# A change to a kernel

A Trainium2 kernel in raw Bass. Each change is traced through the code before it is run; then its result is given, and at the end why.

## The inputs

From the reference program:

~~~python
kernel_name = 'mk_hybrid_d1_jaxref_r8_67a14b'
~~~

The reference program's inputs, by name, type and shape:

~~~text
L0_attn_a_x: float32 [2, 2048, 128]
L0_attn_a_norm_w: float32 [128]
L0_attn_a_in_proj_w: float32 [772, 128]
L0_attn_a_conv_w: float32 [256, 4]
L0_attn_a_conv_b: float32 [256]
L0_attn_a_A_log: float32 [4]
L0_attn_a_D: float32 [4]
L0_attn_a_dt_bias: float32 [4]
L0_attn_a_out_proj_w: float32 [128, 256]
L0_attn_b_Wq: float32 [128, 128]
L0_attn_b_Wk: float32 [128, 128]
L0_attn_b_Wv: float32 [128, 128]
L0_attn_b_Wo: float32 [128, 128]
L0_ffn_norm_g: float32 [128]
L0_ffn_norm_b: float32 [128]
L0_ffn_slot_g: float32 [128]
L0_ffn_slot_b: float32 [128]
L0_ffn_scale: float32 [1]
L0_ffn_slot_embeds: float32 [16, 64, 128]
L0_ffn_Wg: float32 [16, 128, 256]
L0_ffn_bg: float32 [16, 256]
L0_ffn_Wu: float32 [16, 128, 256]
L0_ffn_bu: float32 [16, 256]
L0_ffn_Wd: float32 [16, 256, 128]
L0_ffn_bd: float32 [16, 128]
~~~

## The kernel

This version passes the check below. Parts that the changes do not touch are left out, as marked.

~~~python
import concourse.bass as bass
from concourse import mybir
from contextlib import ExitStack
F32 = mybir.dt.float32
F16 = mybir.dt.float16
ACT = mybir.ActivationFunctionType
ALU = mybir.AluOpType
AX = mybir.AxisListType
P = 128
BATCH, SEQ, DM = 2, 2048, 128
TILES = SEQ // P
NT = BATCH * TILES
LN_EPS, RMS_EPS, ATT_EPS = 1e-5, 1e-6, 1e-8
CH = 256
NH, HD = 4, 64
TAPS = 4
PROJ = 2 * CH + 2 * P
NE, SLOTS, FF = 16, 64, 256
NS = NE * SLOTS
EW = 3 * FF
SB = NS // P
AH, AD = 16, 8
AE = AD + 1
def wait(eng, sem, value):
    if isinstance(value, int) and value <= 0:
        return
    eng.wait_ge(sem, value)
# ... lines 28 to 30 left out
def periods(eng, plan, steps):
# ... lines 32 to 36 left out
    end = (steps - 2 - max(aheads)) // 2 + 1
    for i in range(-max(aheads), 4):
        body(0, i)
    with eng.Fori(2, end) as r:
        body(r, 0)
# ... lines 42 to 47 stand in the diff
    with ExitStack() as ctx:
        def sb(name, shape, dt=F32):
            return ctx.enter_context(nc.sbuf_tensor(name, shape, dt))
        def sem(name):
# ... lines 52 to 57 stand in the diff
        b_nat = sb("b_nat", [NE, 2, FF])
        bd_nat = sb("bd_nat", [NE, DM])
        se_st = sb("se_st", [P, SB, 6])
        se_half = sb("se_half", [P, 4, SB])
        se_v, se_sd, se_y, se_t = (sb(f"se_{w}", [P, 1, SB]) for w in ("v", "sd", "y", "t"))
        se_mean, se_scale = sb("se_mean", [P, SB]), sb("se_scale", [P, SB])
        cols = sb("cols", [P, 8])
        se32 = sb("se32", [P, NS])
        dskip = sb("dskip", [P, 2])
        tb = [ctx.enter_context(nc.psum_tensor(f"prep_ps{i}", [P, 512], F32)) for i in range(8)]
# ... lines 68 to 73 left out
        se_dve = sem("se_dve")
        se_root = sem("se_root")
        se_var = sem("se_var")
        se_scaled = sem("se_scaled")
        tr_done = sem("tr_done")
# ... lines 79 to 88 stand in the diff
            jobs.append((wa_nat[:, k, :], P, c.wqkvT[:, k * P:(k + 1) * P], "copy"))
        jobs.append((wa_nat[:, 3, :], P, c.waoT[:, :], "copy"))
        for which, dst in ((0, c.bgT), (1, c.buT)):
            for k in range(2):
                jobs.append((b_nat[:, which, k * P:(k + 1) * P], NE, dst[:, k, :], "copy"))
        jobs.append((bd_nat[:, :], NE, c.bdT[:, :], "copy"))
        for j in range(SB):
            jobs.append((se_nat[:, j, :], P, se32[:, j * P:(j + 1) * P], "slot"))
        first_se = len(jobs) - SB
        xf = c.x[:, :, :, :].rearrange("p b t d -> p (b t) d")
        block = ctx.enter_context(nc.Block(no_gpsimd_drain=True))
        @block.sync
        def _(sp):
            sp.dma_start(wp_nat[:, :, :], c.in_proj_w[0:PROJ, :].rearrange("(k p) d -> p k d", p=P)).then_inc(w_in, 16)
            sp.dma_start(wdt_nat[:, :], c.in_proj_w[PROJ:PROJ + NH, :]).then_inc(w_in, 16)
# ... lines 104 to 111 left out
            sp.dma_start(c.alog[:, :], c.A_log.rearrange("(a h) -> a h", a=1).broadcast_to([P, NH])).then_inc(cols_in, 16)
            sp.dma_start(c.dtb[:, :], c.dt_bias.rearrange("(a h) -> a h", a=1).broadcast_to([P, NH])).then_inc(cols_in, 16)
# ... lines 114 to 118 left out
        def _(act):
            act.dma_start(se_nat[:, :, :], c.slot_embeds.rearrange("e s d -> (e s) d")
                          .rearrange("(j p) d -> p j d", p=P)).then_inc(se_in, 16)
            for k, v in enumerate((c.norm_w, c.slot_g, c.slot_b)):
                act.dma_start(cols[:, k:k + 1], v.rearrange("(p a) -> p a", a=1)).then_inc(cols_in, 16)
            act.dma_start(cols[:, 3:4], c.scale.rearrange("(p a) -> p a", a=1).broadcast_to([P, 1])).then_inc(cols_in, 16)
# ... lines 125 to 130 left out
            for n, (src, rows, dst, how) in enumerate(jobs):
# ... lines 132 to 134 left out
                ps = tb[n % 8][:, 0:rows]
                if how == "norm":
                    nc.scalar.activation(dst, ps, ACT.Copy, scale=cols[:, 0:1]).then_inc(ev_act, 1)
                elif how == "slot":
                    nc.scalar.activation(dst, ps, ACT.Identity, scale=cols[:, 4:5], bias=cols[:, 5:6]).then_inc(ev_act, 1)
                elif how == "half":
                    nc.scalar.activation(dst, ps, ACT.Copy, scale=0.5).then_inc(ev_act, 1)
# ... lines 142 to 147 stand in the diff
            for b in range(BATCH):
                pool.dma_start(c.x[:, b, :, :], c.x_dram[b].rearrange("(t p) d -> p t d", p=P)).then_inc(x_in, 16)
            nc.gpsimd.memset(c.ident[:, :], 0.0).then_inc(masks_zero, 1)
            nc.gpsimd.memset(c.ones[:, :], 1.0).then_inc(masks_zero, 1)
            nc.gpsimd.memset(c.mask_blk[:, :, :], 1.0).then_inc(masks_zero, 1)
# ... lines 153 to 166 left out
            nc.gpsimd.tensor_tensor(c.sel[:, :], se32[:, :], c.seh[:, :], ALU.subtract).then_inc(se_lo, 1)
            pool.wait_ge(se_lo, 1)
        @block.vector
        def _(dve):
# ... lines 171 to 179 left out
            for j in range(SB):
                nc.vector.tensor_scalar(se_nat[:, j, :], se_nat[:, j, :], se_mean[:, j:j + 1], se_scale[:, j:j + 1],
                                        ALU.subtract, ALU.mult).then_inc(se_scaled, 1)
            dve.wait_ge(cols_in, 16 * 12)
            nc.vector.tensor_scalar(cols[:, 4:6], cols[:, 1:3], cols[:, 3:4], None, ALU.mult).then_inc(se_dve, 1)
            dve.wait_ge(se_dve, 9)
            nc.vector.tensor_scalar(c.dcol[:, :], dskip[:, :], 0.5, None, ALU.mult)
            dve.wait_ge(x_in, 16 * BATCH)
            with dve.Fori(0, NT // 8) as r:
# ... lines 189 to 194 stand in the diff
            pe.wait_ge(w_in, 16 * 10)
            for n, (src, rows, dst, how) in enumerate(jobs):
                if n >= 8:
                    m = n - 8
# ... lines 199 to 201 left out
                nc.tensor.transpose(tb[n % 8][:, 0:rows], src, c.ident[0:rows, 0:rows]).then_inc(tr_done, 1)
def variance(nc, dve, st, tmp, mean, sem, n):
    nc.vector.tensor_tensor(tmp[:, 0, :], st[:, :, 1], st[:, :, 4], ALU.add)
    nc.vector.tensor_tensor(tmp[:, 2, :], st[:, :, 2], st[:, :, 5], ALU.add)
    chain(dve, sem, nc.vector.tensor_tensor(tmp[:, 1, :], st[:, :, 1], st[:, :, 4], ALU.subtract), n + 1)
    nc.vector.tensor_scalar(mean, tmp[:, 0, :], 0.5, None, ALU.mult)
    chain(dve, sem, nc.vector.scalar_tensor_tensor(out=tmp[:, 1, :], in0=tmp[:, 1, :], scalar=0.25,
                                                   in1=tmp[:, 1, :], op0=ALU.mult, op1=ALU.mult), n + 2)
    chain(dve, sem, nc.vector.scalar_tensor_tensor(out=tmp[:, 3, :], in0=tmp[:, 2, :], scalar=1.0 / DM,
                                                   in1=tmp[:, 1, :], op0=ALU.mult, op1=ALU.add), n + 3)
def inverse_root(nc, dve, v, sd, y, t, outs, sem, n):
    chain(dve, sem, nc.vector.reciprocal(y, sd), n + 1)
    chain(dve, sem, nc.vector.tensor_tensor(t, y, y, ALU.mult), n + 2)
    chain(dve, sem, nc.vector.scalar_tensor_tensor(out=t, in0=t, scalar=-0.5, in1=v, op0=ALU.mult, op1=ALU.mult), n + 3)
    for out, k in outs:
        last = nc.vector.scalar_tensor_tensor(out=out, in0=t[:, k, :], scalar=1.5, in1=y[:, k, :],
                                              op0=ALU.add, op1=ALU.mult)
    return last
def row_scales(nc, c, name, norms):
    with ExitStack() as ctx:
        n = len(norms)
        half = ctx.enter_context(nc.sbuf_tensor(f"{name}_half", [P, 4, NT], F32))
        v, sd, y, t = (ctx.enter_context(nc.sbuf_tensor(f"{name}_{w}", [P, n, NT], F32)) for w in ("v", "sd", "y", "t"))
# ... lines 225 to 229 left out
        def _(dve):
            variance(nc, dve, c.st, half, c.mean[:, :], step, 0)
            for k, (out, a, b) in enumerate(norms):
                last = nc.vector.tensor_scalar(v[:, k, :], half[:, 3, :], a, b, ALU.mult, ALU.add)
# ... lines 234 to 241 left out
def moe_normalise(nc, c, name, xh, xT):
    with ExitStack() as ctx:
        def sem(what):
            return nc.alloc_semaphore(f"{name}_{what}")
        G = 4
        xn = ctx.enter_context(nc.sbuf_tensor(f"{name}_xn", [P, 2, G, DM], F32))
        xa = ctx.enter_context(nc.sbuf_tensor(f"{name}_xa", [P, 2, G * P], F32))
        ps = [ctx.enter_context(nc.psum_tensor(f"{name}_nps{i}", [P, G * P], F32)) for i in range(2)]
        xn_ready, xn_hi, xn_split = sem("xn_ready"), sem("xn_hi"), sem("xn_split")
        transposed, affine, xa_split = sem("transposed"), sem("affine"), sem("xa_split")
        xf = c.x[:, :, :, :].rearrange("p b t d -> p (b t) d")
        block = ctx.enter_context(nc.Block(no_gpsimd_drain=True))
        NG = NT // G
        @block.vector
        def _(dve):
            def normalise(g, pp):
                wait(dve, transposed, g - 1)
                wait(dve, xn_split, g - 1)
                for q in range(G):
                    t = bass.ds(g * G + q, 1)
                    last = nc.vector.tensor_scalar(xn[:, pp, q, :], xf[:, t, :], c.mean[:, t], c.s[:, t],
                                                   ALU.subtract, ALU.mult)
                last.then_inc(xn_ready, 1)
            def low(g, pp):
                dve.wait_ge(affine, g + 1)
                cols = bass.ds(g * (G * P), G * P)
                nc.vector.tensor_tensor(xT[:, 1, cols], xa[:, pp, :], xT[:, 0, cols], ALU.subtract).then_inc(xa_split, 1)
# ... lines 269 to 278 left out
        def _(pool):
            def low(g, pp):
                pool.wait_ge(xn_hi, g + 1)
                t = bass.ds(g * G, G)
                nc.gpsimd.tensor_tensor(xh[:, t, 1, :], xn[:, pp, :, :], xh[:, t, 0, :], ALU.subtract)\
                    .then_inc(xn_split, 1)
# ... lines 285 to 288 left out
            pool.wait_ge(xn_split, NG)
        @block.tensor
        def _(pe):
            def transpose(g, pp):
                pe.wait_ge(xn_ready, g + 1)
# ... lines 294 to 304 left out
        def _(act):
            def apply(g, pp):
                act.wait_ge(xn_ready, g + 1)
                nc.scalar.copy(xh[:, bass.ds(g * G, G), 0, :], xn[:, pp, :, :]).then_inc(xn_hi, 1)
# ... lines 309 to 320 left out
def moe_dispatch(nc, c, name, xh, xT, sT):
    with ExitStack() as ctx:
        def sem(what):
            return nc.alloc_semaphore(f"{name}_{what}")
        NK = SEQ // 512
# ... lines 326 to 338 left out
        SL = [ctx.enter_context(nc.psum_tensor(f"{name}_S{i}", [P, 512], F32)) for i in range(2)]
# ... lines 340 to 350 left out
        def _(pe):
            def logit(r, q, banks=range(NK)):
                i, j, b = step(r, q)
                jj = bass.ds(j * P, P)
                for k in banks:
                    wait(pe, exped, 4 * i - 3 + k)
                    cols = slice(b * SEQ + k * 512, b * SEQ + (k + 1) * 512)
# ... lines 358 to 361 left out
            def transpose(r, q, g):
# ... lines 363 to 365 left out
                for k in range(4):
                    col = (4 * g + k) * P
                    last = nc.tensor.transpose(TB[g % 2][:, k, :], e32[:, b, col:col + P], c.ident[:, :])
                last.then_inc(transposed, 1)
            def collect(r, q, g):
# ... lines 371 to 374 left out
                for k in range(4):
                    t = b * TILES + 4 * g + k
                    first, final = g == 0 and k == 0, g == NK - 1 and k == 3
# ... lines 378 to 416 left out
        def _(dve):
# ... lines 418 to 425 left out
            def low(r, q, g):
                i, j, b = step(r, q)
                dve.wait_ge(hi_ready, 4 * i + g + 1)
                nc.vector.tensor_tensor(el[:, g, :, :], TB[g % 2][:, :, :], eh[:, g, :, :], ALU.subtract)\
                    .then_inc(lo_ready, 1)
# ... lines 431 to 435 left out
            def normalise(r, q):
# ... lines 437 to 440 left out
                nc.vector.scalar_tensor_tensor(out=slots[:, b, :], in0=SL[b][:, 0:P], scalar=rs[:, b, 1:2],
                                               in1=part[:, :], op0=ALU.mult, op1=ALU.add).then_inc(slots_ready, 1)
# ... lines 443 to 464 left out
        def _(act):
# ... lines 466 to 473 left out
            def high(r, q, g):
                i, j, b = step(r, q)
                act.wait_ge(transposed, 4 * i + g + 1)
                wait(act, summed, 4 * i + g - 3)
                nc.scalar.copy(eh[:, g, :, :], TB[g % 2][:, :, :]).then_inc(hi_ready, 1)
            def affine(r, q):
# ... lines 480 to 482 left out
                ps = SL[b][:, 2 * P:3 * P]
                nc.scalar.activation(aff[:, b, :], ps, ACT.Identity, scale=c.gcol[:, 0:1], bias=c.bcol[:, 0:1])
                nc.scalar.activation(sT[:, bass.ds(j, 1), 0, b, :], ps, ACT.Identity,
                                     scale=c.gcol[:, 0:1], bias=c.bcol[:, 0:1]).then_inc(slots_out, 1)
            def body(r, q, first=False, final=False):
                def ahead(k):
                    if not final:
                        exponential(r, q + 1, k)
                high(r, q, 0)
                high(r, q, 1)
                ahead(0)
                ahead(1)
                high(r, q, 2)
                ahead(2)
                high(r, q, 3)
                if not first:
# ... lines 499 to 502 left out
            body(0, 0, first=True)
# ... lines 504 to 508 left out
            body(SB - 1, 1, final=True)
            affine(SB - 1, 1)
        @block.gpsimd
        def _(pool):
            def low(r, q):
                i, j, b = step(r, q)
                pool.wait_ge(slots_out, i + 1)
                nc.gpsimd.tensor_tensor(sT[:, bass.ds(j, 1), 1, b, :], aff[:, b, :].unsqueeze(1),
                                        sT[:, bass.ds(j, 1), 0, b, :], ALU.subtract).then_inc(slots_low, 1)
            with pool.Fori(0, SB) as r:
                low(r, 0)
                low(r, 1)
            pool.wait_ge(slots_low, STEPS)
def moe_experts(nc, c, name, sT, eo):
    with ExitStack() as ctx:
        def sem(what):
            return nc.alloc_semaphore(f"{name}_{what}")
        def sb(what, shape, dt=F32):
            return ctx.enter_context(nc.sbuf_tensor(f"{name}_{what}", shape, dt))
        def pb(what):
            return ctx.enter_context(nc.psum_tensor(f"{name}_{what}", [P, 512], F32))
        FB = FF // P
        gate, hid = sb("gate", [P, 2, 2, FB, P]), sb("hid", [P, 2, 2, FB, P])
        hh, hl = sb("hh", [P, 2, 2, FB, P], F16), sb("hl", [P, 2, 2, FB, P], F16)
        oT = sb("oT", [P, 2, BATCH, P])
        HB = [[pb(f"H{pj}{e2}").ap().rearrange("p (w k s) -> p w k s", w=2, k=FB) for e2 in range(2)]
              for pj in range(2)]
        DB = [pb(f"D{pj}").ap()[:, 0:2 * P].rearrange("p (e s) -> p e s", e=2) for pj in range(2)]
# ... lines 537 to 547 left out
                body(2 * r + 1, 1)
                body(2 * r + 2, 0)
            body(SB - 1, 1)
            body(SB, 0)
        def exists(j, ahead):
# ... lines 553 to 563 stand in the diff
                e = 2 * j + e2
                wait(pe, hid_ready, e - 3)
# ... lines 566 to 572 stand in the diff
                pe.wait_ge(hid_lo, e + 1)
# ... lines 574 to 580 stand in the diff
                pe.wait_ge(biased, j + 1)
                wait(pe, out_lo, j - 1)
                for b in range(BATCH):
                    last = nc.tensor.transpose(OB[pj][:, b, :], oT[:, pj, b, :], c.ident[:, :])
                last.then_inc(out_transposed, 1)
# ... lines 586 to 596 left out
        def _(act):
            def gelu(j, pj, e2):
                e = 2 * j + e2
                act.wait_ge(up_done, e + 1)
                wait(act, hid_ready, e - 3)
                for k in range(FB):
                    last = nc.scalar.activation(gate[:, pj, e2, k, :], HB[pj][e2][:, 0, k, :], ACT.Gelu,
                                                bias=c.bgT[:, k, bass.ds(e, 1)])
                last.then_inc(gate_ready, 1)
            def high(j, pj, e2):
                e = 2 * j + e2
                act.wait_ge(hid_ready, e + 1)
                wait(act, down_done, e - 3)
                nc.scalar.copy(hh[:, pj, e2, :, :], hid[:, pj, e2, :, :]).then_inc(hid_hi, 1)
            def out_high(j, pj):
                act.wait_ge(out_transposed, j + 1)
                nc.scalar.copy(eo[:, :, bass.ds(j, 1), 0, :], OB[pj][:, :, :]).then_inc(out_hi, 1)
            def body(j, pj):
# ... lines 615 to 619 left out
                if exists(j, 1):
                    high(j + 1, 1 - pj, 0)
                    high(j + 1, 1 - pj, 1)
            periods(act, body)
        @block.gpsimd
        def _(pool):
            def low(j, pj, e2):
                e = 2 * j + e2
                pool.wait_ge(hid_hi, e + 1)
                wait(pool, down_done, e - 3)
                nc.gpsimd.tensor_tensor(hl[:, pj, e2, :, :], hid[:, pj, e2, :, :], hh[:, pj, e2, :, :], ALU.subtract)\
                    .then_inc(hid_lo, 1)
            def body(j, pj):
                if exists(j, 1):
                    low(j + 1, 1 - pj, 0)
                    low(j + 1, 1 - pj, 1)
# ... lines 636 to 638 left out
        def _(dve):
            def hidden(j, pj, e2):
                e = 2 * j + e2
                dve.wait_ge(gate_ready, e + 1)
                wait(dve, hid_lo, e - 3)
                for k in range(FB):
                    last = nc.vector.scalar_tensor_tensor(out=hid[:, pj, e2, k, :], in0=HB[pj][e2][:, 1, k, :],
                                                          scalar=c.buT[:, k, bass.ds(e, 1)], in1=gate[:, pj, e2, k, :],
                                                          op0=ALU.add, op1=ALU.mult)
# ... lines 648 to 671 left out
def moe_combine(nc, c, name, xT, eo, store):
    with ExitStack() as ctx:
        def sem(what):
            return nc.alloc_semaphore(f"{name}_{what}")
        NK = NS // 512
# ... lines 677 to 694 left out
        def _(pe):
            def logit(r, q):
                i, t, b = step(r, q)
                wait(pe, exped, i - 1)
                tok = bass.ds(b * SEQ + t * P, P)
# ... lines 700 to 705 left out
            def transpose(r, q):
                i, t, b = step(r, q)
                pe.wait_ge(exped, i + 1)
                for g in range(2):
                    wait(pe, lo_ready, 2 * i + g - 1)
                    for k in range(4):
                        col = (4 * g + k) * P
# ... lines 713 to 727 left out
        def _(dve):
# ... lines 729 to 733 left out
            def low(g):
                def piece(r, q):
                    i, t, b = step(r, q)
                    dve.wait_ge(hi_ready, 2 * i + g + 1)
                    sl = slice(4 * g, 4 * g + 4)
                    nc.vector.tensor_tensor(el[:, b, sl, :], TB[g][:, :, :], eh[:, b, sl, :], ALU.subtract)\
                        .then_inc(lo_ready, 1)
                return piece
# ... lines 742 to 747 left out
            def add(r, q):
                i, t, b = step(r, q)
                dve.wait_ge(part_ready, i + 1)
                xt = c.x[:, b, bass.ds(t, 1), :]
                nc.vector.scalar_tensor_tensor(out=xt, in0=OB[b][:, 0:P], scalar=rs[:, b, 1:2], in1=xt,
                                               op0=ALU.mult, op1=ALU.add).then_inc(main_added, 1)
# ... lines 754 to 757 left out
            plan = ((peak, 1), (add, -2), (inverse, 0), (low(0), 0), (low(1), 0))
# ... lines 759 to 761 left out
            def add(r, q):
                i, t, b = step(r, q)
                pool.wait_ge(main_added, i + 1)
                xt = c.x[:, b, bass.ds(t, 1), :].rearrange("p a d -> p (a d)")
                nc.gpsimd.tensor_tensor(xt, xt, part[:, b, :], ALU.add).then_inc(x_ready, 1)
# ... lines 767 to 769 left out
        def _(act):
# ... lines 771 to 777 left out
            def high(g):
                def piece(r, q):
                    i, t, b = step(r, q)
                    act.wait_ge(transposed, 2 * i + g + 1)
                    wait(act, summed, i - 1)
                    nc.scalar.copy(eh[:, b, 4 * g:4 * g + 4, :], TB[g][:, :, :]).then_inc(hi_ready, 1)
                return piece
# ... lines 785 to 791 left out
            periods(act, ((partial, -2), (high(0), 0), (high(1), 0), (exponential, 1)), STEPS)
# ... lines 793 to 813 left out
def moe(nc, c, name, store=False):
    row_scales(nc, c, f"{name}_rows", [(c.s, 1 + LN_EPS, LN_EPS * LN_EPS)])
    with ExitStack() as ctx:
        xT = ctx.enter_context(nc.sbuf_tensor(f"{name}_xT", [P, 2, BATCH * SEQ], F16))
        sT = ctx.enter_context(nc.sbuf_tensor(f"{name}_sT", [P, SB, 2, BATCH, P], F16))
        eo = ctx.enter_context(nc.sbuf_tensor(f"{name}_eo", [P, BATCH, SB, 2, DM], F16))
        with ExitStack() as tokens:
            xh = tokens.enter_context(nc.sbuf_tensor(f"{name}_xh", [P, NT, 2, DM], F16))
            moe_normalise(nc, c, f"{name}_norm", xh, xT)
            moe_dispatch(nc, c, f"{name}_disp", xh, xT, sT)
        moe_experts(nc, c, f"{name}_exp", sT, eo)
        moe_combine(nc, c, f"{name}_comb", xT, eo, store)
def ssm_inputs(nc, c, name, xT, dt_half, a, ecum, etot):
    with ExitStack() as ctx:
        def sem(what):
            return nc.alloc_semaphore(f"{name}_{what}")
# ... lines 830 to 836 stand in the diff
        ps = [ctx.enter_context(nc.psum_tensor(f"{name}_ps{i}", [P, G * P], F32)) for i in range(2)]
# ... lines 838 to 844 stand in the diff
        dts = DT[:, 0:NT * NH].rearrange("p (t h) -> p t h", h=NH)
        block = ctx.enter_context(nc.Block(no_gpsimd_drain=True))
        @block.vector
        def _(dve):
            def normalise(g, pp):
                wait(dve, transposed, g - 1)
                for q in range(G):
                    t = bass.ds(g * G + q, 1)
# ... lines 853 to 882 stand in the diff
            nc.vector.scalar_tensor_tensor(out=neg[:, :, :], in0=raw[:, :, :], scalar=-1.0, in1=raw[:, :, :],
                                           op0=ALU.mult, op1=ALU.min).then_inc(neg_ready, 1)
            dve.wait_ge(act_step, 2)
            chain(dve, dve_step, nc.vector.tensor_scalar(up[:, :, :], ex[:, :, :], 1.0, None, ALU.add), 2)
            nc.vector.reciprocal(rc[:, :, :], up[:, :, :]).then_inc(neg_ready, 1)
            chain(dve, dve_step, nc.vector.tensor_scalar(neg[:, :, :], up[:, :, :], -1.0, None, ALU.add), 3)
            chain(dve, dve_step, nc.vector.tensor_tensor(ex[:, :, :], ex[:, :, :], neg[:, :, :], ALU.subtract), 4)
            chain(dve, dve_step, nc.vector.tensor_tensor(ex[:, :, :], ex[:, :, :], rc[:, :, :], ALU.mult), 5)
# ... lines 891 to 894 left out
            nc.vector.tensor_scalar(dt_half[:, :, :], raw[:, :, :], 0.5, None, ALU.mult)
            nc.vector.scalar_tensor_tensor(out=a[:, :, :], in0=raw[:, :, :], scalar=-1.0,
                                           in1=ea[:, :].unsqueeze(1).broadcast_to([P, NT, NH]),
                                           op0=ALU.mult, op1=ALU.mult).then_inc(a_ready, 1)
        @block.tensor
# ... lines 900 to 948 stand in the diff
            act.wait_ge(neg_ready, 2)
            nc.scalar.activation(lg[:, :, :], up[:, :, :], ACT.Ln).then_inc(act_step, 1)
            act.wait_ge(sums_done, 1)
            nc.scalar.activation(ecum[:, :, :].rearrange("p t h -> p (t h)"), CU[:, 0:P], ACT.Exp)
            nc.scalar.activation(etot[:, :, :].rearrange("p t h -> p (t h)"), CU[:, P:2 * P], ACT.Exp)
def ssm_scan(nc, c, name, xT, dt_half, a, ecum, etot):
    with ExitStack() as ctx:
        def sem(what):
            return nc.alloc_semaphore(f"{name}_{what}")
        def sb(what, shape):
            return ctx.enter_context(nc.sbuf_tensor(f"{name}_{what}", shape, F32))
# ... lines 960 to 965 left out
        am, dd = sb("am", [P, BATCH, NH, P]), sb("dd", [P, BATCH, NH, P])
        gm, pr = sb("gm", [P, BATCH, P]), sb("pr", [P, BATCH, NH, P])
        xt, xw = sb("xt", [P, BATCH, NH, HD]), sb("xw", [P, BATCH, NH, HD])
        bt = sb("bt", [P, 2, BATCH, P])
        st = sb("st", [P, BATCH, NH, HD])
        yo, y = sb("yo", [P, BATCH, NH, HD]), sb("y", [P, BATCH, CH])
        gd, gt = sb("gd", [P, 2, BATCH, P]), sb("gt", [P, 2, BATCH, P])
        ew = sb("ew", [P, 2, EW])
        def pb(what, shape):
            return ctx.enter_context(nc.psum_tensor(f"{name}_{what}", shape, F32))
        ZB, XB, CB = pb("ZB", [P, 2, BATCH, P]), pb("XB", [P, 2, BATCH, P]), pb("CB", [P, 2, BATCH, P])
        DB = [pb("DB0", [P, NH, P]), pb("DB1", [P, NH, P])]
# ... lines 978 to 987 left out
        yo_ready, y_ready, st_step, st_ready = sem("yo_ready"), sem("y_ready"), sem("st_step"), sem("st_ready")
        gd_ready, gt_ready = sem("gd_ready"), sem("gt_ready")
        am_ready, pr_ready = sem("am_ready"), sem("pr_ready")
        zeroed, from_state_done = sem("zeroed"), sem("from_state_done")
# ... lines 992 to 998 stand in the diff
        block = ctx.enter_context(nc.Block(no_gpsimd_drain=True))
        def at(r, q):
            return 2 * r + q, q % 2
        @block.tensor
        def _(pe):
            def project(bank, col, frees, done):
                def piece(r, q):
# ... lines 1006 to 1015 stand in the diff
                k, pp = at(r, q)
                pe.wait_ge(am_ready, k + 1)
                wait(pe, dd_ready, k)
                for b in range(BATCH):
                    last = nc.tensor.matmul(DB[b][:, :, :], c.after[:, :], am[:, b, :, :], start=True, stop=True)
# ... lines 1021 to 1048 left out
            def within(r, q):
# ... lines 1050 to 1053 left out
                for b in range(BATCH):
                    for h in range(NH):
                        col = b * CH + h * HD
                        last = nc.tensor.matmul(YB[:, col:col + HD], pr[:, b, h, :], xt[:, b, h, :], start=True, stop=True)
# ... lines 1058 to 1074 left out
            def project_out(r, q):
                k, pp = at(r, q)
                pe.wait_ge(gt_ready, k + 1)
                for b in range(BATCH):
                    for n in range(2):
                        last = nc.tensor.matmul(YB[:, b * P:(b + 1) * P], gt[:, n, b, :], c.woutT[:, n, :],
# ... lines 1081 to 1083 left out
            periods(pe, ((x_transpose, 0), (project_out, -1), (project(XB, CH, (xs_ready,), x_proj), 2),
                         (from_state, 0), (decay, 1), (within, 0), (products, 1), (increment, 0), (y_transpose, 0),
                         (project(ZB, 0, (zg_ready,), z_proj), 2),
                         (project(CB, 2 * CH, (bc_ready, gm_ready, bt_ready), bc_proj), 2)), K)
        @block.scalar
        def _(act):
# ... lines 1090 to 1103 left out
            def bc_copy(r, q):
# ... lines 1105 to 1107 left out
                nc.scalar.copy(bc[:, pp, :, :, :], CB[:, :, :, :]).then_inc(bc_ready, 1)
# ... lines 1109 to 1113 left out
            def state_part(r, q):
# ... lines 1115 to 1117 left out
                for b in range(BATCH):
                    for h in range(NH):
                        col = b * CH + h * HD
# ... lines 1121 to 1135 left out
            def b_copy(r, q):
# ... lines 1137 to 1139 left out
                nc.scalar.copy(bt[:, pp, :, :].rearrange("p b n -> p (b n)"), CBf[:, 2 * P:4 * P]).then_inc(bt_ready, 1)
            def high_weights(r, q):
                e, pp = at(r, q)
                act.wait_ge(ew_in[pp], 24 * (e - pp) + 48)
                nc.scalar.copy(c.ewh[:, bass.ds(e, 1), :], ew[:, pp, :].unsqueeze(1)).then_inc(ew_hi, 1)
# ... lines 1145 to 1148 left out
        def _(pool):
            def decays(r, q):
# ... lines 1151 to 1154 left out
                nc.gpsimd.tensor_tensor(am[:, :, :, :], upto, each, ALU.mult).then_inc(am_ready, 1)
# ... lines 1156 to 1177 left out
            def low_weights(r, q):
                e, pp = at(r, q)
                pool.wait_ge(ew_hi, e + 1)
                nc.gpsimd.tensor_tensor(c.ewl[:, bass.ds(e, 1), :], ew[:, pp, :].unsqueeze(1),
                                        c.ewh[:, bass.ds(e, 1), :], ALU.subtract).then_inc(ew_split, 1)
# ... lines 1183 to 1204 left out
        def _(dve):
            def flat(v):
                return v.rearrange("p n b t -> p (n b t)")
            def weighted_x(r, q):
# ... lines 1209 to 1212 left out
                nc.vector.tensor_tensor(
                    xt[:, :, :, :], TB[:, :].rearrange("p (b h e) -> p b h e", b=BATCH, h=NH),
                    of_tile(dt_half, k).unsqueeze(3).broadcast_to([P, BATCH, NH, HD]), ALU.mult).then_inc(xt_ready, 1)
# ... lines 1216 to 1226 left out
            def taps(r, q):
                k, pp = at(r, q)
                dve.wait_ge(tap_ready, k + 1)
                for tap in range(1, TAPS):
                    for n in range(2):
                        last = nc.vector.scalar_tensor_tensor(
                            out=cv[:, n, :, :], in0=xs[:, pp, n, :, tap:tap + P], scalar=c.convw[:, n, tap:tap + 1],
                            in1=cv[:, n, :, :], op0=ALU.mult, op1=ALU.add)
# ... lines 1235 to 1237 left out
            def z_gate(r, q):
                k, pp = at(r, q)
                dve.wait_ge(zt_ready, k + 1)
                nc.vector.scalar_tensor_tensor(out=flat(zg[:, pp, :, :, :]), in0=flat(zt[:, :, :, :]), scalar=1.0,
                                               in1=flat(ZB[:, :, :, :]), op0=ALU.add, op1=ALU.mult).then_inc(zg_ready, 1)
            def x_gate(r, q):
# ... lines 1244 to 1246 left out
                nc.vector.scalar_tensor_tensor(out=flat(xg[:, pp, :, :, :]), in0=flat(th[:, :, :, :]), scalar=1.0,
                                               in1=flat(cv[:, :, :, :]), op0=ALU.add, op1=ALU.mult).then_inc(xg_ready, 1)
            def causal(r, q):
# ... lines 1250 to 1252 left out
                nc.vector.tensor_tensor(gm[:, :, :], CBf[:, 0:BATCH * P].rearrange("p (b t) -> p b t", b=BATCH),
                                        c.upto[:, :].unsqueeze(1).broadcast_to([P, BATCH, P]), ALU.mult)\
# ... lines 1255 to 1269 left out
            def gate(r, q):
                k, pp = at(r, q)
                dve.wait_ge(yT_done, k + 1)
                for n in range(2):
                    last = nc.vector.scalar_tensor_tensor(
                        out=gd[:, n, :, :].rearrange("p b t -> p (b t)"),
                        in0=xg[:, pp, n, :, :].rearrange("p b t -> p (b t)"), scalar=c.dcol[:, n:n + 1],
                        in1=YB[:, n * BATCH * P:(n + 1) * BATCH * P], op0=ALU.mult, op1=ALU.add)
                chain(dve, gd_ready, last, k + 1)
                wait(dve, out_done, k)
                nc.vector.tensor_tensor(gt[:, :, :, :], gd[:, :, :, :], zg[:, pp, :, :, :], ALU.mult)\
                    .then_inc(gt_ready, 1)
            dve.wait_ge(zeroed, 2)
            periods(dve, ((weighted_x, 0), (residual, -1), (taps, 1), (z_gate, 1), (x_gate, 1), (add_up, 0),
                          (causal, 1), (update, 0), (gate, 0), (stats, -1)), K)
# ... lines 1285 to 1293 stand in the diff
def linear_attention(nc, c):
    row_scales(nc, c, "att_rows", [(c.r1, 1.0, LN_EPS)])
    with ExitStack() as ctx:
        def sem(what):
            return nc.alloc_semaphore(f"att_{what}")
        def sb(what, shape):
            return ctx.enter_context(nc.sbuf_tensor(f"att_{what}", shape, F32))
        KV = AH * AE * AD
        HE = AH * AE
        HEADS = ((0, 6), (6, 11), (11, 16))
        PARTS = len(HEADS)
        shift = sb("shift", [P, NT])
        xn, xT = sb("xn", [P, 2, DM]), sb("xT", [P, 2, P])
        ex, qk = sb("ex", [P, 2, 2 * DM]), sb("qk", [P, 2, 2 * DM])
        neg = sb("neg", [P, 2 * DM])
        vx, kv = sb("vx", [P, 2, AH, AE]), sb("kv", [P, 2, KV])
        qT, st = sb("qT", [P, 2, P]), sb("st", [P, BATCH, HE])
        w, half = sb("w", [P, 2, HE, AD]), sb("half", [P, 2, HE, AD // 2])
# ... lines 1312 to 1314 left out
        o, oT = sb("o", [P, 2, DM]), sb("oT", [P, 2, P])
        def pb(what):
            return ctx.enter_context(nc.psum_tensor(f"att_{what}", [P, 512], F32))
# ... lines 1318 to 1321 left out
        xn_ready, x_transposed, xT_ready, qkv_done = sem("xn_ready"), sem("x_transposed"), sem("xT_ready"), sem("qkv_done")
# ... lines 1323 to 1335 left out
        def _(pe):
            def x_transpose(r, q):
                i, t, b = at(r, q)
                pe.wait_ge(xn_ready, i + 1)
                wait(pe, xT_ready, i)
                nc.tensor.transpose(XB[:, 0:P], xn[:, b, :], c.ident[:, :]).then_inc(x_transposed, 1)
            def project(r, q):
                i, t, b = at(r, q)
                pe.wait_ge(xT_ready, i + 1)
                wait(pe, qk_ready, i)
                nc.tensor.matmul(QB[:, 0:3 * DM], xT[:, b, :], c.wqkvT[:, :], start=True, stop=True)\
                    .then_inc(qkv_done, 1)
            def q_transpose(r, q):
# ... lines 1349 to 1351 left out
                nc.tensor.transpose(QT[:, 0:P], qk[:, b, 0:DM], c.ident[:, :]).then_inc(q_transposed, 1)
            def increment(r, q):
# ... lines 1354 to 1356 left out
                nc.tensor.matmul(SB_[:, 0:HE], qk[:, b, DM:2 * DM], vx[:, b, :, :], start=True, stop=True)\
# ... lines 1358 to 1387 left out
        def _(act):
            def normalise(r, q):
# ... lines 1390 to 1392 left out
                nc.scalar.activation(xn[:, b, :], c.x[:, b, bass.ds(t, 1), :].rearrange("p a d -> p (a d)"),
                                     ACT.Identity, scale=c.r1[:, tt], bias=shift[:, tt]).then_inc(xn_ready, 1)
            def o_copy(r, q):
# ... lines 1396 to 1398 left out
                nc.scalar.copy(oT[:, b, :], OB[:, 0:P]).then_inc(oT_ready, 1)
            def x_copy(r, q):
# ... lines 1401 to 1403 left out
                nc.scalar.copy(xT[:, b, :], XB[:, 0:P]).then_inc(xT_ready, 1)
            def q_copy(r, q):
# ... lines 1406 to 1408 left out
                nc.scalar.copy(qT[:, b, :], QT[:, 0:P]).then_inc(qT_ready, 1)
# ... lines 1410 to 1419 left out
            def inter_copy(r, q):
# ... lines 1421 to 1423 left out
                nc.scalar.copy(inter[:, b, :], INTER).then_inc(inter_ready, 1)
# ... lines 1425 to 1456 left out
        def _(dve):
            def features(r, q):
# ... lines 1459 to 1465 left out
                nc.vector.scalar_tensor_tensor(out=qk[:, b, :], in0=QB[:, 0:2 * DM], scalar=0.0, in1=ex[:, b, :],
                                               op0=ALU.max, op1=ALU.add).then_inc(qk_ready, 1)
            def read(r, q):
                i, t, b = at(r, q)
                wait(dve, folded, i - 1)
                for n, (lo, hi) in enumerate(HEADS):
# ... lines 1472 to 1474 left out
                    nc.vector.tensor_tensor(
                        w[:, b, lo * AE:hi * AE, :].rearrange("p (h e) d -> p h e d", e=AE),
                        CUM[n][:, 0:(hi - lo) * AE * AD].rearrange("p (h e d) -> p h e d", e=AE, d=AD),
                        qb, ALU.mult).then_inc(w_ready, 1)
            def reduce(r, q):
# ... lines 1480 to 1482 left out
                nc.vector.tensor_reduce(own[:, :, :].rearrange("p h e -> p (h e)"), half[:, b, :, :], AX.X, ALU.add)\
# ... lines 1484 to 1497 left out
            def output(r, q):
# ... lines 1499 to 1501 left out
                nc.vector.tensor_tensor(o[:, b, :].rearrange("p (h e) -> p h e", e=AD), num[:, :, 0:AD],
                                        rden[:, :].unsqueeze(2).broadcast_to([P, AH, AD]), ALU.mult).then_inc(o_ready, 1)
            def mask_increment(r, q):
# ... lines 1505 to 1507 left out
                nc.vector.tensor_tensor(inc[:, :], SB_[:, 0:HE], c.mask_blk[:, :, :].rearrange("p h e -> p (h e)"),
                                        ALU.mult).then_inc(inc_masked, 1)
# ... lines 1510 to 1518 left out
            nc.vector.scalar_tensor_tensor(out=shift[:, :], in0=c.mean[:, :], scalar=-1.0, in1=c.r1[:, :],
                                           op0=ALU.mult, op1=ALU.mult).then_inc(shift_ready, 1)
# ... lines 1521 to 1524 left out
def build(nc, c, stages):
    with ExitStack() as ctx:
        def sb(name, shape, dt=F32):
            return ctx.enter_context(nc.sbuf_tensor(name, shape, dt))
        c.x = sb("x_res", [P, BATCH, TILES, DM])
        c.ident, c.ones = sb("ident", [P, P]), sb("ones", [P, P])
# ... lines 1531 to 1537 stand in the diff
        c.ewh, c.ewl = sb("ewh", [P, NE, EW], F16), sb("ewl", [P, NE, EW], F16)
        c.gcol, c.bcol = sb("gcol", [P, 1]), sb("bcol", [P, 1])
        c.convw, c.convb, c.dcol = sb("convw", [P, 2, TAPS]), sb("convb", [P, 2]), sb("dcol", [P, 2])
        c.alog, c.dtb = sb("alog", [P, NH]), sb("dtb", [P, NH])
        c.mean, c.r1, c.s = sb("mean", [P, NT]), sb("r1", [P, NT]), sb("s", [P, NT])
# ... lines 1543 to 1553 left out
def kernel(**inputs):
# ... lines 1555 to 1561 left out
    for name, short in NAMES.items():
        a = _np.ascontiguousarray(inputs[name])
        arrays[f"in_{short}"] = a
        args[short] = nc.dram_tensor(f"in_{short}", a.shape, _mybir.dt.from_np(a.dtype), kind="ExternalInput").ap()
    core.__dict__.update(args)
    core.out_dram = nc.dram_tensor("out", (BATCH, SEQ, DM), _mybir.dt.float32, kind="ExternalOutput").ap()
# ... lines 1568 to 1570 left out
~~~

## The check

Each version is built for the chip and then run in the instruction-level simulator with its race detector on. The run must end, and the outputs must be finite and agree with the reference within bounds. A version can fail by a data race, a semaphore race, a deadlock, NaN or inf, wrong values, a read of memory that it has not written, or a refusal by the build. The simulator fills memory that was never written with NaN and refuses most reads of bytes that still belong to an earlier tile. The race detector takes semaphore waits and drains, with what follows from them, as order. Queue order serves between TensorE's matmuls and transposes, except in the row-tile case below; on another engine it does not order a compute instruction's write after an earlier compute instruction's read, whatever the distance. It also counts as data races, when nothing orders them, two engines on one PSUM bank and 32-partition quadrant, reads included; two matmuls from different row tiles of one tiling mode into one bank and quadrant; and two Pool instructions in which different Q7 cores both read or both write the same 16 partitions, the cores being counted from each operand's start partition. A wait on an engine's compute instruction covers its earlier compute instructions. Most reads of SBUF or PSUM bytes last written under another tensor's name are refused, padding included.

## Change 1, to the kernel above

~~~diff
--- before.py
+++ after.py
@@ -42,6 +42,11 @@
         body(r, 1)
     for i in range(2 * end, steps - min(aheads)):
         body(0, i)
+def split_product(nc, out, left, right, first=True, final=True):
+    (lh, ll), (rh, rl) = left, right
+    nc.tensor.matmul(out, lh, rh, start=first, stop=False)
+    nc.tensor.matmul(out, lh, rl, start=False, stop=False)
+    return nc.tensor.matmul(out, ll, rh, start=False, stop=final)
 class Core:
     pass
 def prepare(nc, c):
@@ -52,6 +57,7 @@
             return nc.alloc_semaphore(name)
         wp_nat = sb("wp_nat", [P, PROJ // P, DM])
         wdt_nat = sb("wdt_nat", [NH, DM])
+        wpT = sb("wpT", [P, PROJ + NH])
         wout_nat = sb("wout_nat", [DM, CH])
         wa_nat = sb("wa_nat", [P, 4, DM])
         se_nat = sb("se_nat", [P, SB, DM])
@@ -79,10 +85,11 @@
         ev_act = sem("ev_act")
         se_hi = sem("se_hi")
         se_lo = sem("se_lo")
+        wp_hi = sem("wp_hi")
         jobs = []
         for k in range(PROJ // P):
-            jobs.append((wp_nat[:, k, :], P, c.wpT[:, k * P:(k + 1) * P], "norm"))
-        jobs.append((wdt_nat[:, :], NH, c.wpT[:, PROJ:PROJ + NH], "norm"))
+            jobs.append((wp_nat[:, k, :], P, wpT[:, k * P:(k + 1) * P], "norm"))
+        jobs.append((wdt_nat[:, :], NH, wpT[:, PROJ:PROJ + NH], "norm"))
         for k in range(2):
             jobs.append((wout_nat[:, k * P:(k + 1) * P], P, c.woutT[:, k, :], "half"))
         for k in range(3):
@@ -142,6 +149,7 @@
                 else:
                     nc.scalar.copy(dst, ps).then_inc(ev_act, 1)
             act.wait_ge(ev_act, len(jobs))
+            nc.scalar.copy(c.wph[:, :], wpT[:, :]).then_inc(wp_hi, 1)
             nc.scalar.copy(c.seh[:, :], se32[:, :]).then_inc(se_hi, 1)
         @block.gpsimd
         def _(pool):
@@ -189,6 +197,8 @@
                 for q in range(8):
                     t = bass.ds(8 * r + q, 1)
                     nc.vector.bn_stats(c.st[:, t, :], xf[:, t, :])
+            dve.wait_ge(wp_hi, 1)
+            nc.vector.tensor_tensor(c.wpl[:, :], wpT[:, :], c.wph[:, :], ALU.subtract)
         @block.tensor
         def _(pe):
             pe.wait_ge(masks_ready, 1)
@@ -553,11 +563,6 @@
             return not isinstance(j, int) or 0 <= j + ahead < SB
         @block.tensor
         def _(pe):
-            def split_product(out, whole_w, whole_x, first, final):
-                (wh, wl), (xh, xl) = whole_w, whole_x
-                nc.tensor.matmul(out, wh, xh, start=first, stop=False)
-                nc.tensor.matmul(out, wh, xl, start=False, stop=False)
-                return nc.tensor.matmul(out, wl, xh, start=False, stop=final)
             def weights(e, col):
                 return [w[:, bass.ds(e, 1), col:col + P].rearrange("p a m -> p (a m)") for w in (c.ewh, c.ewl)]
             def up(j, pj, e2):
@@ -566,7 +571,7 @@
                 rows = [sT[:, bass.ds(j, 1), half, :, e2 * SLOTS:(e2 + 1) * SLOTS] for half in range(2)]
                 for which in range(2):
                     for k in range(FB):
-                        last = split_product(HB[pj][e2][:, which, k, :], weights(e, which * FF + k * P), rows, True, True)
+                        last = split_product(nc, HB[pj][e2][:, which, k, :], weights(e, which * FF + k * P), rows)
                 last.then_inc(up_done, 1)
             def down(j, pj, e2):
                 e = 2 * j + e2
@@ -574,7 +579,7 @@
                 if e2 == 0:
                     wait(pe, biased, j - 1)
                 for k in range(FB):
-                    last = split_product(DB[pj][:, e2, :], weights(e, 2 * FF + k * P),
+                    last = split_product(nc, DB[pj][:, e2, :], weights(e, 2 * FF + k * P),
                                          (hh[:, pj, e2, k, :], hl[:, pj, e2, k, :]), k == 0, k == FB - 1)
                 last.then_inc(down_done, 1)
             def to_slots(j, pj):
@@ -830,7 +835,7 @@
         def sb(what, shape):
             return ctx.enter_context(nc.sbuf_tensor(f"{name}_{what}", shape, F32))
         G, NG = 4, NT // 4
-        xn, xa = sb("xn", [P, 2, G, DM]), sb("xa", [P, 2, G * P])
+        xn = sb("xn", [P, 2, G, DM])
         gain, shift = sb("gain", [P, NT]), sb("shift", [P, NT])
         raw, neg, ex, up, lg, rc = (sb(n, [P, NT, NH]) for n in ("raw", "neg", "ex", "up", "lg", "rc"))
         ea = sb("ea", [P, NH])
@@ -838,7 +843,7 @@
         DT = ctx.enter_context(nc.psum_tensor(f"{name}_DT", [P, 512], F32))
         CU = ctx.enter_context(nc.psum_tensor(f"{name}_CU", [P, 512], F32))
         xn_ready, gain_ready, transposed = sem("xn_ready"), sem("gain_ready"), sem("transposed")
-        xa_ready, xT_ready, dt_done = sem("xa_ready"), sem("xT_ready"), sem("dt_done")
+        xh_ready, xT_ready, dt_done = sem("xh_ready"), sem("xT_ready"), sem("dt_done")
         dve_step, neg_ready, act_step, a_ready, sums_done = (
             sem("dve_step"), sem("neg_ready"), sem("act_step"), sem("a_ready"), sem("sums_done"))
         xf = c.x[:, :, :, :].rearrange("p b t d -> p (b t) d")
@@ -853,30 +858,22 @@
                     last = nc.vector.tensor_scalar(xn[:, pp, q, :], xf[:, t, :], c.mean[:, t], c.s[:, t],
                                                    ALU.subtract, ALU.mult)
                 last.then_inc(xn_ready, 1)
-            def add(g):
-                dve.wait_ge(xn_ready, g + 1)
-                for q in range(G // 2, G):
-                    t = bass.ds(g * G + q, 1)
-                    nc.vector.tensor_scalar(xf[:, t, :], xf[:, t, :], gain[:, t], shift[:, t], ALU.mult, ALU.add)
-            def keep(g, pp):
-                dve.wait_ge(xa_ready, g + 1)
-                nc.vector.tensor_copy(xT[:, bass.ds(g * (G * P), G * P)], xa[:, pp, :]).then_inc(xT_ready, 1)
+            def low(g, pp):
+                dve.wait_ge(xh_ready, g + 1)
+                cols = bass.ds(g * (G * P), G * P)
+                nc.vector.tensor_tensor(xT[:, 1, cols], ps[pp][:, :], xT[:, 0, cols], ALU.subtract).then_inc(xT_ready, 1)
             nc.vector.tensor_scalar(gain[:, :], c.r1[:, :], 1.0, None, ALU.add)
             nc.vector.scalar_tensor_tensor(out=shift[:, :], in0=c.mean[:, :], scalar=-1.0, in1=c.r1[:, :],
                                            op0=ALU.mult, op1=ALU.mult).then_inc(gain_ready, 1)
-            dve.wait_ge(gain_ready, 1)
             normalise(0, 0)
             normalise(1, 1)
-            add(0)
-            keep(0, 0)
+            low(0, 0)
             with dve.Fori(0, NG // 2 - 1) as r:
                 g = 2 * r + 1
                 for q in range(2):
                     normalise(g + q + 1, q % 2)
-                    add(g + q)
-                    keep(g + q, (q + 1) % 2)
-            add(NG - 1)
-            keep(NG - 1, 1)
+                    low(g + q, (q + 1) % 2)
+            low(NG - 1, 1)
             dve.wait_ge(dt_done, NG)
             bias = c.dtb[:, :].unsqueeze(1).broadcast_to([P, NT, NH])
             chain(dve, dve_step, nc.vector.tensor_tensor(raw[:, :, :], dts, bias, ALU.add), 1)
@@ -900,49 +897,48 @@
         def _(pe):
             def transpose(g, pp):
                 pe.wait_ge(xn_ready, g + 1)
-                wait(pe, xa_ready, g - 1)
+                wait(pe, xT_ready, g - 1)
                 for q in range(G):
                     last = nc.tensor.transpose(ps[pp][:, q * P:(q + 1) * P], xn[:, pp, q, :], c.ident[:, :])
                 last.then_inc(transposed, 1)
-            def project(g, pp):
-                pe.wait_ge(xa_ready, g + 1)
+            def project(g):
+                pe.wait_ge(xT_ready, g + 1)
                 for q in range(G):
-                    last = nc.tensor.matmul(DT[:, bass.ds((g * G + q) * NH, NH)], xa[:, pp, q * P:(q + 1) * P],
-                                            c.wpT[:, PROJ:PROJ + NH], start=True, stop=True)
+                    tok = bass.ds((g * G + q) * P, P)
+                    last = split_product(nc, DT[:, bass.ds((g * G + q) * NH, NH)], (xT[:, 0, tok], xT[:, 1, tok]),
+                                         (c.wph[:, PROJ:PROJ + NH], c.wpl[:, PROJ:PROJ + NH]))
                 last.then_inc(dt_done, 1)
             transpose(0, 0)
             transpose(1, 1)
+            project(0)
             with pe.Fori(1, NG // 2) as r:
                 for q in range(2):
-                    project(2 * r + q - 2, q)
                     transpose(2 * r + q, q)
-            project(NG - 2, 0)
-            project(NG - 1, 1)
+                    project(2 * r + q - 1)
+            project(NG - 1)
             pe.wait_ge(a_ready, 1)
             av = a[:, :, :].rearrange("p t h -> p (t h)")
             nc.tensor.matmul(CU[:, 0:P], c.upto[:, :], av, start=True, stop=True)
             nc.tensor.matmul(CU[:, P:2 * P], c.ones[:, :], av, start=True, stop=True).then_inc(sums_done, 1)
         @block.scalar
         def _(act):
-            def evacuate(g, pp):
+            def high(g, pp):
                 act.wait_ge(transposed, g + 1)
-                wait(act, xT_ready, g - 1)
-                wait(act, dt_done, g - 1)
-                nc.scalar.copy(xa[:, pp, :], ps[pp][:, :]).then_inc(xa_ready, 1)
+                nc.scalar.copy(xT[:, 0, bass.ds(g * (G * P), G * P)], ps[pp][:, :]).then_inc(xh_ready, 1)
             def add(g):
                 act.wait_ge(xn_ready, g + 1)
-                for q in range(G // 2):
+                for q in range(G):
                     t = bass.ds(g * G + q, 1)
                     nc.scalar.activation(xf[:, t, :], xf[:, t, :], ACT.Identity, scale=gain[:, t], bias=shift[:, t])
             nc.scalar.activation(ea[:, :], c.alog[:, :], ACT.Exp).then_inc(act_step, 1)
             act.wait_ge(gain_ready, 1)
-            evacuate(0, 0)
+            high(0, 0)
             add(0)
-            evacuate(1, 1)
+            high(1, 1)
             add(1)
             with act.Fori(1, NG // 2) as r:
                 for q in range(2):
-                    evacuate(2 * r + q, q)
+                    high(2 * r + q, q)
                     add(2 * r + q)
             act.wait_ge(neg_ready, 1)
             nc.scalar.activation(ex[:, :, :], neg[:, :, :], ACT.Exp).then_inc(act_step, 1)
@@ -992,7 +988,7 @@
         CBf = CB[:, :, :, :].rearrange("p n b t -> p (n b t)")
         ew_in, ew_hi, ew_split = [sem("ew_in0"), sem("ew_in1")], sem("ew_hi"), sem("ew_split")
         K = TILES
-        xTb = xT[:, :].rearrange("p (b l) -> p b l", b=BATCH)
+        xTb = xT[:, :, :].rearrange("p s (b l) -> p s b l", b=BATCH)
         def of_tile(v, k):
             return v[:, :, :].rearrange("p (b t) h -> p b t h", b=BATCH)[:, :, bass.ds(k, 1), :]\
                 .rearrange("p b a h -> p (b a) h")
@@ -1006,10 +1002,10 @@
                     k, pp = at(r, q)
                     for free in frees:
                         wait(pe, free, k)
-                    tok = xTb[:, :, bass.ds(k * P, P)]
+                    tokens = [xTb[:, half, :, bass.ds(k * P, P)] for half in range(2)]
                     for n in range(2):
-                        last = nc.tensor.matmul(bank[:, n, :, :], c.wpT[:, col + n * P:col + (n + 1) * P], tok,
-                                                start=True, stop=True)
+                        cols = slice(col + n * P, col + (n + 1) * P)
+                        last = split_product(nc, bank[:, n, :, :], (c.wph[:, cols], c.wpl[:, cols]), tokens)
                     last.then_inc(done, 1)
                 return piece
             def decay(r, q):
@@ -1285,9 +1281,9 @@
 def ssm(nc, c):
     row_scales(nc, c, "ssm_rows", [(c.r1, 1.0, LN_EPS), (c.s, 1 + RMS_EPS, LN_EPS * RMS_EPS)])
     with ExitStack() as ctx:
-        def sb(what, shape):
-            return ctx.enter_context(nc.sbuf_tensor(f"ssm_{what}", shape, F32))
-        xT = sb("xT", [P, BATCH * SEQ])
+        def sb(what, shape, dt=F32):
+            return ctx.enter_context(nc.sbuf_tensor(f"ssm_{what}", shape, dt))
+        xT = sb("xT", [P, 2, BATCH * SEQ], F16)
         tables = [sb(n, [P, NT, NH]) for n in ("dt_half", "a", "ecum", "etot")]
         ssm_inputs(nc, c, "ssm_in", xT, *tables)
         ssm_scan(nc, c, "ssm", xT, *tables)
@@ -1531,7 +1527,8 @@
         c.upto, c.after = sb("upto", [P, P]), sb("after", [P, P])
         c.st = sb("st", [P, NT, 6])
         c.mask_blk = sb("mask_blk", [P, AH, AE])
-        c.wpT, c.woutT = sb("wpT", [P, PROJ + NH]), sb("woutT", [P, 2, DM])
+        c.wph, c.wpl = sb("wph", [P, PROJ + NH], F16), sb("wpl", [P, PROJ + NH], F16)
+        c.woutT = sb("woutT", [P, 2, DM])
         c.wqkvT, c.waoT = sb("wqkvT", [P, 3 * DM]), sb("waoT", [P, DM])
         c.seh, c.sel = sb("seh", [P, NS], F16), sb("sel", [P, NS], F16)
         c.bgT, c.buT, c.bdT = sb("bgT", [P, 2, NE]), sb("buT", [P, 2, NE]), sb("bdT", [P, NE])
~~~

### Trace

1. Hunks in order.
- Module-level `split_product(nc, out, left, right, first, final)` is added: three matmuls, hi·hi, hi·lo, lo·hi.
- `prepare` gets a local F32 `wpT` [P, 772], 3088 bytes per partition.
- Semaphore `wp_hi` is added; the jobs "norm" now write the local `wpT`.
- ACT copies `wpT` to `c.wph`; DVE subtracts into `c.wpl`.
- The experts' nested `split_product` goes; `up` and `down` call the new one.
- `ssm_inputs`: `xa` goes, `xa_ready` becomes `xh_ready`, DVE `add` and `keep` go, DVE `low` comes, PE `project` reads `xT`, and ACT `high` writes `xT[:, 0]`; ACT `add` covers all four q.
- `ssm_scan`: `xTb` is 4-D and `project` uses the split product.
- `ssm`: `xT` becomes [P, 2, 4096] F16. `build`: `c.wph` and `c.wpl` replace `c.wpT`.

2. Is `wpT` fully written before the ACT copy? PROJ = 2*256 + 2*128 = 768, so six "norm" jobs write columns 0..767 and the `wdt_nat` job writes 768..771. Every printed evacuation increments `ev_act`, and `act.wait_ge(ev_act, len(jobs))` stands before `nc.scalar.copy(c.wph[:, :], wpT[:, :])`. All 772 columns are complete, including for ACT reading its own results.

3. Is DVE's `c.wpl` read ordered? `dve.wait_ge(wp_hi, 1)` is met only by the ACT copy, which follows the `ev_act` wait, so both `wpT` and `c.wph` are covered. One F32 and one F16 SBUF input with F16 output is the form DVE already runs in `moe_normalise`. All start at partition 0, so the different-quadrant hang does not arise.

4. Can the new DVE wait close a cycle? ACT needs all the jobs; the slot jobs need `se_scaled` and the `cols[:, 4:6]` result. Both are issued on DVE before the bn_stats loop and before the new wait. The loop's `x_in` comes from Pool's DMAs. Nothing printed waits for the DVE subtraction, so ACT reaches the copy and DVE ends. The subtraction has no increment; its readers are in a later Block, and only the gpsimd drain is switched off. `c.st`, written last on DVE before, crosses to its reader by the same block end.

5. Experts: does the move alter flags? `up` passed True, True and now takes those defaults. `down` passes k == 0 and k == FB - 1, FB = 2: k=0 starts, k=1 adds three more. Each group finishes before another start in its bank, so clearing the bank's written-bits harms no open group.

6. `ssm_inputs` ring, NG = 8. PE: transpose(0), transpose(1), project(0); r=1: transpose(2), project(1), transpose(3), project(2); r=3: transpose(6), project(5), transpose(7), project(6); then project(7). Each group appears once, so `dt_done` reaches 8. DVE: normalise 0, 1, low(0); r=0 has g=1: normalise(2,0), low(1,1), normalise(3,1), low(2,0); r=2 has g=5: normalise(6), low(5), normalise(7), low(6); then low(7,1). Parities match the group number throughout.

7. Does it start and keep going? transpose(0) needs `xn_ready` 1. ACT high(0) needs `transposed` 1 and gives `xh_ready` 1. low(0) gives `xT_ready` 1, and project(0) runs. normalise(2) waits `transposed` 1. transpose(2) waits `xn_ready` 3 and `xT_ready` 1. Middle, transpose(5): `xn_ready` 6 and `xT_ready` 4; DVE issues low(3) before normalise(5), so both come. normalise(5) needs `transposed` 4, from transpose(3), which needs `xn_ready` 4 and `xT_ready` 2. Last, transpose(7) needs `xT_ready` 6 from low(5), which precedes normalise(7). ACT waits only on `transposed` and `xn_ready`, both increasing. No cycle appears.

8. Can ACT and DVE meet on one PSUM bank? Both read `ps[pp]`. low(g) waits `xh_ready` g+1, hence after ACT's read of group g. ACT's next read of that bank is high(g+2), behind transpose(g+2), which waits `xT_ready` g+1, incremented by low(g). PE's overwrite is behind both reads through the same wait. DT is its own bank, and DVE reads it only after `dt_done` 8.

9. Removed waits: ACT's waits on `xT_ready` and `dt_done` protected `xa`, which is gone. `xT` columns g*512..g*512+511 are written once per half, so no reuse needs a guard. project(g) reads both halves after `xT_ready` g+1; that DVE instruction followed `xh_ready` g+1, which covers ACT's half too.

10. ACT `add` now takes tiles 4g..4g+3. Does it overwrite `xf` before DVE has read it? normalise(g) reads all four and its last increments `xn_ready`; add(g) waits g+1. normalise(g+1) reads other tiles. `gain` and `shift` reach ACT through `gain_ready` 1, whose increment sits on the second of the two DVE instructions. DVE's removed `dve.wait_ge(gain_ready, 1)` served only its own `add`; normalise reads `c.mean` and `c.s`. For `xn` reuse, normalise(g) waits `transposed` g-1, that is group g-2's transposes complete.

11. Operands of the DT product: stationary `xT[:, 0, tok]` is [128, 128] F16, moving `c.wph[:, 768:772]` is [128, 4] F16, and out is 4 columns. start on one token tile clears bits across DT's bank, but the skill's PSUM page states that data stays; the following two matmuls add on the four columns just set. The next start touches only finished columns' bits. The result is xh·wh + xh·wl + xl·wh.

12. Scan: `xT` viewed as p s b l; `xTb[:, half, :, ds(k*P, P)]` is [P, 2, 128], matching `bank[:, n, :, :]` at 256 columns. Columns b*2048 + k*128 equal the (b t) order in which groups wrote them. Three matmuls for n=0 end before n=1 starts in the same bank. The `done` increment sits on the last one, and the `free` waits are unchanged. Between the Blocks no running read of `xT` is left.

13. Values: normalised tokens stay near at most sqrt(128) ≈ 11, far inside fp16. Each residual leaves about 2^-22 relative, and the dropped lo·lo term is of that order. For weights near 0.05 an fp16 subnormal residual still resolves about 6e-8. The change in the outputs is small against a fair bound.

14. Space: `xT` 4096*4 = 2*4096*2 = 16384 bytes, the same. wph + wpl = 3088 bytes, as the old `c.wpT`. `xa` frees 4096 bytes. Only `prepare` grows, by 3088, with printed residents roughly 80 KB and its own buffers about 22 KB. The name "wpT" is used once. No printed line still names `c.wpT` or `xa_ready`, and none in `ssm_inputs` names `xa`; the left-out lines cannot be checked.

15. Weighing: no fault was found. The riskiest new access is DVE's read of `ps[pp]` right after ACT's read of the same bank, closed by `dve.wait_ge(xh_ready, g + 1)` on one side and `wait(pe, xT_ready, g - 1)` on the other. What remains is the unseen lines and the check's bounds. The forecast is a pass.

Verdict before the run: it passes the check (chance of passing: 93 in 100).

### Result

The version passed the check.

## Why change 1 passed

A near version deadlocked:

~~~text
DeadlockException: Deadlock detected!
simulate(): machine quiescent with 30 timeline(s) still parked — deadlock:
  core 0 I-1092: parked on SemWait { wait: SyncWait { sync_type: semaphore, id: 97, ant_name: Some("barrier_Pool_Activation_PE_DVE_SP_release"), wait_mode: sem_ge_imm, wait_value: Some(1), wait_reg: None }, receive_overhead_ns: 0 }
  core 0 I-1093: parked on SemWait { wait: SyncWait { sync_type: semaphore, id: 96, ant_name: Some("barrier_Pool_Activation_PE_DVE_SP_gather"), wait_mode: sem_ge_imm, wait_value: Some(4), wait_reg: None }, receive_overhead_ns: 8 }
[cut]
~~~

From that version to this one:

~~~diff
--- before.py
+++ after.py
@@ -863,4 +863,7 @@
                 cols = bass.ds(g * (G * P), G * P)
                 nc.vector.tensor_tensor(xT[:, 1, cols], ps[pp][:, :], xT[:, 0, cols], ALU.subtract).then_inc(xT_ready, 1)
+            nc.vector.tensor_scalar(gain[:, :], c.r1[:, :], 1.0, None, ALU.add)
+            nc.vector.scalar_tensor_tensor(out=shift[:, :], in0=c.mean[:, :], scalar=-1.0, in1=c.r1[:, :],
+                                           op0=ALU.mult, op1=ALU.mult).then_inc(gain_ready, 1)
             normalise(0, 0)
             normalise(1, 1)
~~~

The rule comes from the code: ACT's wait needs an increment that some instruction still issues. ACT runs `act.wait_ge(gain_ready, 1)` before `high(0, 0)`, and all of its group work stands behind it. The change removes DVE's `add`, which read `gain` and `shift`, and DVE's own wait on `gain_ready`. The two DVE instructions that form these tables must stay, because ACT's `add` now uses them for all four tiles of a group. The second carries `.then_inc(gain_ready, 1)`, the only printed increment.

The near version lacks exactly those two instructions. ACT then stops at 0 of 1, and `xh_ready` never rises. DVE stops in `low(0, 0)`, `xT_ready` stays 0, and PE stops in `project(0)`. The message shows a quiescent machine with 30 timelines parked, among them I-1092 and I-1093 on the barrier's release and gather semaphores. Those waits fit a block end that the stuck engines never reach. The visible part does not name `gain_ready`; the link comes from the diff, whose restored lines hold the only printed increment of it.

With the increment present, the ring moves. The shared banks are held by `dve.wait_ge(xh_ready, g + 1)` between ACT's and DVE's reads, and by `wait(pe, xT_ready, g - 1)` before PE overwrites them. The near version on a chip is not run; its wait would have no increment there either.

The trace in hindsight. The forecast was right. Steps 6 to 10 decided it: they walk the ring for NG = 8, and step 10 names the second DVE instruction as the source of `gain_ready` 1. Step 7's sentence that ACT waits only on `transposed` and `xn_ready` is false: ACT first runs `act.wait_ge(gain_ready, 1)`, the wait at which the near version stops, and after the group loop it waits on `neg_ready` and `sums_done`. Step 10 supplies the source of `gain_ready` 1, so the forecast still holds. The final step ranks the shared PSUM read as riskiest; the near run shows that the kept table writes were another place to break. The recount agrees: 772 columns, 3088 bytes, 16384 bytes for `xT`, and `xT_ready` 4 for transpose(5). The result settles the doubts about left-out lines and the check's bounds in steps 13 to 15.

To carry over. When a change moves work from one engine to another and deletes the old engine's readers and wait, check that the instructions producing the moved work's operands, and the increment on the last of them, remain ahead of the surviving wait.
